# Q/K row transposes on the tensor engine moved to float32r operands through aliased SBUF views

A Trainium2 kernel in raw Bass, reviewed for correctness before it was run.

## The reference

~~~python
import numpy as np
import jax
import jax.numpy as jnp
def _softmax(x, axis=-1):
    return jax.nn.softmax(x, axis=axis)
def _gelu(x):
    return jax.nn.gelu(x, approximate=True)
def _silu(x):
    return jax.nn.silu(x)
def _sigmoid(x):
    return jax.nn.sigmoid(x)
def _layernorm(x, axis=-1, eps=1e-05):
    m = jnp.mean(x, axis=axis, keepdims=True)
    v = jnp.var(x, axis=axis, keepdims=True)
    return (x - m) / jnp.sqrt(v + eps)
def _scatter_add(tgt, idx, src, axis=0):
    return tgt.at[idx].add(src)
def _segment_sum(src, seg, n):
    return jax.ops.segment_sum(src, seg, n)
kernel_name = 'mk_adaln_d1_jaxref_r8_75536b'
def setup_inputs(seed: int=0):
    np.random.seed(seed)
    _w = jnp.asarray
    def _L0_attn_setup():
        import jax, jax.numpy as jnp
        import numpy as np
        B, S, E = (2, 256, 256)
        H, KV, D = (16, 4, 128)
        WIN = 128
        CAP = 50.0
        EPS = 1e-06
        def _rotate_half(x):
            x1, x2 = jnp.split(x, 2, axis=-1)
            return jnp.concatenate([-x2, x1], axis=-1)
        def _rope_tables(seq_len, head_dim):
            half = head_dim // 2
            inv_freq = 1.0 / 10000.0 ** (jnp.arange(0, half, dtype=jnp.float32) / half)
            angles = jnp.outer(jnp.arange(seq_len, dtype=jnp.float32), inv_freq)
            angles = jnp.concatenate([angles, angles], axis=-1)
            return (jnp.cos(angles)[None, :, None, :], jnp.sin(angles)[None, :, None, :])
        key = jax.random.key(seed)
        ks = jax.random.split(key, 5)
        return {'hidden_states': jax.random.normal(ks[0], (B, S, E), jnp.float32), 'wq': 0.02 * jax.random.normal(ks[1], (E, H * D), jnp.float32), 'wk': 0.02 * jax.random.normal(ks[2], (E, KV * D), jnp.float32), 'wv': 0.02 * jax.random.normal(ks[3], (E, KV * D), jnp.float32), 'wo': 0.02 * jax.random.normal(ks[4], (H * D, E), jnp.float32), 'query_scale': jnp.ones((D,), jnp.float32), 'key_scale': jnp.ones((D,), jnp.float32)}
    _L0_attn_in = _L0_attn_setup()
    def _L0_ffn_setup():
        import jax, jax.numpy as jnp
        import numpy as np
        import math
        GOLDEN_CENTER = 1.0 / math.e
        GOLDEN_LOWER = 0.5 - math.log(4.0 / 3.0)
        GOLDEN_UPPER = 0.5
        B, T, D = (4, 128, 256)
        E = 8
        F = 1024 // (E // 2)
        R = 64
        NL = 2
        def _router_weights(x, Wr, temperature):
            logits = jnp.einsum('btd,de->bte', x, Wr)
            inhibition = jax.nn.sigmoid(logits / temperature)
            in_zone = (inhibition >= GOLDEN_LOWER) & (inhibition <= GOLDEN_UPPER)
            distance = jnp.abs(inhibition - GOLDEN_CENTER)
            w = jnp.exp(-distance / 0.1) * in_zone.astype(x.dtype)
            wsum = w.sum(axis=-1, keepdims=True)
            no_expert = wsum < 1e-08
            fb = jnp.exp(-distance / 0.3)
            _, top2 = jax.lax.top_k(fb, 2)
            fb_mask = jax.nn.one_hot(top2, E, dtype=x.dtype).sum(axis=-2)
            fb_w = fb * fb_mask
            fb_w = fb_w / jnp.clip(fb_w.sum(axis=-1, keepdims=True), 1e-08)
            w = jnp.where(no_expert, fb_w, w)
            return w / jnp.clip(w.sum(axis=-1, keepdims=True), 1e-08)
        key = jax.random.key(seed)
        ks = jax.random.split(key, 13)
        s = 0.02
        x = jax.random.normal(ks[0], (B, T, D), dtype=jnp.float32)
        Wg = jax.random.normal(ks[1], (E, D, F), dtype=jnp.float32) * s
        Wu = jax.random.normal(ks[2], (E, D, F), dtype=jnp.float32) * s
        Wd = jax.random.normal(ks[3], (E, F, D), dtype=jnp.float32) * s
        Ga = jax.random.normal(ks[4], (NL, D, R), dtype=jnp.float32) * s
        Gb = jax.random.normal(ks[5], (NL, R, F), dtype=jnp.float32) * s
        Ua = jax.random.normal(ks[6], (NL, D, R), dtype=jnp.float32) * s
        Ub = jax.random.normal(ks[7], (NL, R, F), dtype=jnp.float32) * s
        Da = jax.random.normal(ks[8], (NL, F, R), dtype=jnp.float32) * s
        Db = jax.random.normal(ks[9], (NL, R, D), dtype=jnp.float32) * s
        Wr = jax.random.normal(ks[10], (D, E), dtype=jnp.float32) * s
        temperature = jnp.ones((1,), dtype=jnp.float32)
        return {'x': x, 'Wg': Wg, 'Wu': Wu, 'Wd': Wd, 'Ga': Ga, 'Gb': Gb, 'Ua': Ua, 'Ub': Ub, 'Da': Da, 'Db': Db, 'Wr': Wr, 'temperature': temperature}
    _L0_ffn_in = _L0_ffn_setup()
    _L0_c = _w((lambda *s: np.random.randn(*s).astype(np.float32) * 0.05)(8, 256))
    _L0_wmod = _w((lambda *s: np.random.randn(*s).astype(np.float32) * 0.05)(256, 6 * 256) * 256 ** (-0.5))
    _d = {'L0_attn_hidden_states': _L0_attn_in['hidden_states'], 'L0_attn_wq': _L0_attn_in['wq'], 'L0_attn_wk': _L0_attn_in['wk'], 'L0_attn_wv': _L0_attn_in['wv'], 'L0_attn_wo': _L0_attn_in['wo'], 'L0_attn_query_scale': _L0_attn_in['query_scale'], 'L0_attn_key_scale': _L0_attn_in['key_scale'], 'L0_ffn_Wg': _L0_ffn_in['Wg'], 'L0_ffn_Wu': _L0_ffn_in['Wu'], 'L0_ffn_Wd': _L0_ffn_in['Wd'], 'L0_ffn_Ga': _L0_ffn_in['Ga'], 'L0_ffn_Gb': _L0_ffn_in['Gb'], 'L0_ffn_Ua': _L0_ffn_in['Ua'], 'L0_ffn_Ub': _L0_ffn_in['Ub'], 'L0_ffn_Da': _L0_ffn_in['Da'], 'L0_ffn_Db': _L0_ffn_in['Db'], 'L0_ffn_Wr': _L0_ffn_in['Wr'], 'L0_ffn_temperature': _L0_ffn_in['temperature'], 'L0_c': _L0_c, 'L0_wmod': _L0_wmod}
    _x0 = _d['L0_attn_hidden_states']
    _d['L0_attn_hidden_states'] = jax.random.normal(jax.random.fold_in(jax.random.key(seed), 1), (8, 256, 256), dtype=_x0.dtype)
    del _x0
    return _d
def reference(L0_attn_hidden_states, L0_attn_wq, L0_attn_wk, L0_attn_wv, L0_attn_wo, L0_attn_query_scale, L0_attn_key_scale, L0_ffn_Wg, L0_ffn_Wu, L0_ffn_Wd, L0_ffn_Ga, L0_ffn_Gb, L0_ffn_Ua, L0_ffn_Ub, L0_ffn_Da, L0_ffn_Db, L0_ffn_Wr, L0_ffn_temperature, L0_c, L0_wmod):
    def _L0_attn_ref(hidden_states, wq, wk, wv, wo, query_scale, key_scale):
        import jax, jax.numpy as jnp
        import numpy as np
        B, S, E = (2, 256, 256)
        H, KV, D = (16, 4, 128)
        WIN = 128
        CAP = 50.0
        EPS = 1e-06
        def _rotate_half(x):
            x1, x2 = jnp.split(x, 2, axis=-1)
            return jnp.concatenate([-x2, x1], axis=-1)
        def _rope_tables(seq_len, head_dim):
            half = head_dim // 2
            inv_freq = 1.0 / 10000.0 ** (jnp.arange(0, half, dtype=jnp.float32) / half)
            angles = jnp.outer(jnp.arange(seq_len, dtype=jnp.float32), inv_freq)
            angles = jnp.concatenate([angles, angles], axis=-1)
            return (jnp.cos(angles)[None, :, None, :], jnp.sin(angles)[None, :, None, :])
        b, s, e = hidden_states.shape
        q = (hidden_states @ wq).reshape(b, s, H, D)
        k = (hidden_states @ wk).reshape(b, s, KV, D)
        v = (hidden_states @ wv).reshape(b, s, KV, D)
        cos, sin = _rope_tables(s, D)
        q = q * cos + _rotate_half(q) * sin
        k = k * cos + _rotate_half(k) * sin
        q = q / (jnp.linalg.norm(q, axis=-1, keepdims=True) + EPS) * query_scale
        k = k / (jnp.linalg.norm(k, axis=-1, keepdims=True) + EPS) * key_scale
        k = jnp.repeat(k, H // KV, axis=2)
        v = jnp.repeat(v, H // KV, axis=2)
        scale = 1.0 / np.sqrt(D).astype(np.float32)
        scores = jnp.einsum('bqhd,bkhd->bhqk', q, k) * scale
        scores = jnp.tanh(scores / CAP) * CAP
        pos = jnp.arange(s)
        win_mask = jnp.abs(pos[:, None] - pos[None, :]) <= WIN
        scores = jnp.where(win_mask[None, None], scores, -jnp.inf)
        attn = jax.nn.softmax(scores, axis=-1)
        out = jnp.einsum('bhqk,bkhd->bqhd', attn, v).reshape(b, s, H * D)
        return out @ wo
    def _L0_ffn_ref(x, Wg, Wu, Wd, Ga, Gb, Ua, Ub, Da, Db, Wr, temperature):
        import jax, jax.numpy as jnp
        import numpy as np
        import math
        GOLDEN_CENTER = 1.0 / math.e
        GOLDEN_LOWER = 0.5 - math.log(4.0 / 3.0)
        GOLDEN_UPPER = 0.5
        B, T, D = (4, 128, 256)
        E = 8
        F = 1024 // (E // 2)
        R = 64
        NL = 2
        def _router_weights(x, Wr, temperature):
            logits = jnp.einsum('btd,de->bte', x, Wr)
            inhibition = jax.nn.sigmoid(logits / temperature)
            in_zone = (inhibition >= GOLDEN_LOWER) & (inhibition <= GOLDEN_UPPER)
            distance = jnp.abs(inhibition - GOLDEN_CENTER)
            w = jnp.exp(-distance / 0.1) * in_zone.astype(x.dtype)
            wsum = w.sum(axis=-1, keepdims=True)
            no_expert = wsum < 1e-08
            fb = jnp.exp(-distance / 0.3)
            _, top2 = jax.lax.top_k(fb, 2)
            fb_mask = jax.nn.one_hot(top2, E, dtype=x.dtype).sum(axis=-2)
            fb_w = fb * fb_mask
            fb_w = fb_w / jnp.clip(fb_w.sum(axis=-1, keepdims=True), 1e-08)
            w = jnp.where(no_expert, fb_w, w)
            return w / jnp.clip(w.sum(axis=-1, keepdims=True), 1e-08)
        weights = _router_weights(x, Wr, temperature)
        gate = jnp.einsum('btd,edf->ebtf', x, Wg)
        up = jnp.einsum('btd,edf->ebtf', x, Wu)
        gate = gate.at[:NL].add(jnp.einsum('btd,edr,erf->ebtf', x, Ga, Gb))
        up = up.at[:NL].add(jnp.einsum('btd,edr,erf->ebtf', x, Ua, Ub))
        mid = jax.nn.silu(gate) * up
        out = jnp.einsum('ebtf,efd->ebtd', mid, Wd)
        out = out.at[:NL].add(jnp.einsum('ebtf,efr,erd->ebtd', mid[:NL], Da, Db))
        return jnp.einsum('bte,ebtd->btd', weights, out)
    x = L0_attn_hidden_states
    mod = (_silu(L0_c) @ L0_wmod).reshape(L0_c.shape[0], 6, 1, -1)
    sa, ca, ga, sb, cb, gb = (mod[:, 0], mod[:, 1], mod[:, 2], mod[:, 3], mod[:, 4], mod[:, 5])
    ga = (2 * (ga >= 0) - 1) * jnp.maximum(jnp.abs(ga), 0.25)
    gb = (2 * (gb >= 0) - 1) * jnp.maximum(jnp.abs(gb), 0.25)
    h = _layernorm(x, axis=-1) * (1 + ca) + sa
    x = x + ga * _L0_attn_ref(h, L0_attn_wq, L0_attn_wk, L0_attn_wv, L0_attn_wo, L0_attn_query_scale, L0_attn_key_scale)
    h = _layernorm(x, axis=-1) * (1 + cb) + sb
    x = x + gb * _L0_ffn_ref(h, L0_ffn_Wg, L0_ffn_Wu, L0_ffn_Wd, L0_ffn_Ga, L0_ffn_Gb, L0_ffn_Ua, L0_ffn_Ub, L0_ffn_Da, L0_ffn_Db, L0_ffn_Wr, L0_ffn_temperature)
    return x
_drawn_inputs = setup_inputs
def setup_inputs(seed=0):
    import zlib
    import numpy as np
    out = dict(_drawn_inputs(seed))
    spreads = {'L0_attn_query_scale': (1.0, 0.6), 'L0_attn_key_scale': (1.0, 0.6)}
    factors = {'L0_attn_wq': 8.0,
     'L0_attn_wk': 8.0,
     'L0_attn_wv': 8.0,
     'L0_attn_wo': 8.0,
     'L0_ffn_Wg': 8.0,
     'L0_ffn_Wu': 8.0,
     'L0_ffn_Wd': 8.0,
     'L0_ffn_Ga': 8.0,
     'L0_ffn_Gb': 8.0,
     'L0_ffn_Ua': 8.0,
     'L0_ffn_Ub': 8.0,
     'L0_ffn_Da': 8.0,
     'L0_ffn_Db': 8.0,
     'L0_ffn_Wr': 8.0,
     'L0_c': 8.0,
     'L0_wmod': 8.0}
    for name, (base, spread) in spreads.items():
        noise = np.random.default_rng([zlib.crc32(name.encode()), seed]).standard_normal(out[name].shape)
        drawn = base * np.exp(spread * noise) if base else spread * noise
        out[name] = jnp.asarray(drawn.astype(out[name].dtype))
    for name, factor in factors.items():
        out[name] = (out[name] * factor).astype(out[name].dtype)
    return out
~~~

## The kernel before

This version passed the check below.

Parts that the change does not touch are left out, as marked.

~~~python
from contextlib import ExitStack
import numpy as np
import concourse.bass as bass
from concourse import mybir
F32 = mybir.dt.float32
F32R = mybir.dt.float32r
ALU = mybir.AluOpType
ACT = mybir.ActivationFunctionType
AX_X = mybir.AxisListType.X
P = 128
B, S, E = 8, 256, 256
H, KV, D = 16, 4, 128
G = H // KV
WIN, CAP, EPS = 128, 50.0, 1e-6
LN_EPS = 1e-5
NE, F, R, NL = 8, 256, 64, 2
TT = S // P
KT = E // P
NT = B * TT
SLOTS = H // 2
QKV = (2 * KV + H) * D
CHUNK = 512
CHUNKS = QKV // CHUNK
CENTER = 1.0 / np.e
LOWER, UPPER = 0.5 - float(np.log(4.0 / 3.0)), 0.5
SCALE = 1.0 / float(np.sqrt(D)) / CAP
ORDER = (NL, NL + 1, *range(NL), *range(NL + 2, NE))
LOW = {e: n for e, n in enumerate(ORDER) if n < NL}
WK, WQ, WV = 0, (1, 2, 4, 5), 3
PROJ = [("k", 0, 0), ("k", 0, 1), ("q", 0, 0), ("q", 0, 1), ("v", 0, 0), ("q", 1, 0),
        ("q", 1, 1), ("v", 0, 1), ("q", 2, 0), ("q", 2, 1), ("q", 3, 0), ("q", 3, 1)]
NP = len(PROJ)
ROT = [u for u in PROJ if u[0] != "v"]
NR = len(ROT)
NQ = NR - TT
RING = 4
SLOT_PROJ = [[(0, 8)], [(0, 9), (0, 10)], [(0, 11)], [(1, 0), (1, 1)], [(1, 2)], [(1, 3), (1, 4)], [(1, 5)], [(1, 6), (1, 7)]]
SLOT_TURN = [[(0, 5)], [(0, 6)], [(0, 7)], [(0, 8), (0, 9)], [(1, 0)], [(1, 1), (1, 2)], [(1, 3)], [(1, 4)]]
ALL = B * SLOTS
FIRST, LAST = -3, ALL + 1
FIRST_PROJ = {-3: (0, 1), -2: (2, 3), -1: (4, 5), 0: (6, 7), 1: (8, 9), 2: (10, 11)}
FIRST_TURN = {-2: (0, 1), -1: (2, 3), 0: (4,), 1: (5,), 2: (6, 7), 3: (8, 9)}
LOADS = [("w", 0), ("w", 1), ("w", 3), ("w", 2), ("w", 4), ("w", 5), ("o", 0), ("o", 1), ("o", 2), ("o", 3)]
SLOT_SPLIT = {-3: [2], -2: [3], -1: [4], 0: [5], 1: [6], 3: [7], 5: [8], 7: [9]}
RAW_RING = 3
LATE = NT // 4 - 1
TILES = [(e, n) for e in range(2) for n in range(LATE)] + [(0, LATE), (1, LATE)] + [(e, n) for e in range(2, NE) for n in range(NT // 4)]
FIRST_OF = {e: min(m for m, tile in enumerate(TILES) if tile[0] == e) for e in range(NE)}
LAST_OF = {e: max(m for m, tile in enumerate(TILES) if tile[0] == e) for e in range(NE)}
SLOT_UP = {59: [0], 60: [1], 61: [2], 62: [3], 63: [4], 64: [5, 6], 65: [7]}
SLOT_DOWN = {61: [0], 62: [1], 63: [2], 64: [3], 65: [4, 5]}
NEXT = 4
SMOOTH = 14
SLOT_H2 = {56: [0], 57: [1], 59: [2, 4], 60: [3, 5], 63: [6]}
SLOT_EXPERT = {57: [(0, 0)], 58: [(0, 1)], 60: [(0, 2)], 62: [(1, 0), (1, 1)], 63: [(1, 2)]}
SLOT_ROUTE = {59: [0], 60: [1, 2]}
LATE_ROUTE = {NEXT + 1: [0], NEXT + 2: [1, 2]}
LOW_STEPS = {NEXT + 1: [0], NEXT + 2: [1, 2], NEXT + 4: [3], NEXT + 5: [4, 5]}
EXPERT_STEPS = {FIRST_OF[e] - 1 if e == 2 else FIRST_OF[e] - 2: [e] for e in range(2, NE)}
TOKENS = (slice(0, 4 * LATE), slice(4 * LATE, NT))
STEPS = 28
BATCH_OF_H2 = [b for s in sorted(SLOT_H2) for b in SLOT_H2[s]] + [B - 1]
SHARED = 60
def rot_of(p):
    return ROT.index(PROJ[p])
def live(s):
    return 0 <= s < ALL
def units_of(s):
    b, i = divmod(s, SLOTS)
    first = [(0, p) for p in FIRST_PROJ.get(s, ())]
    return first + [(b + later, p) for later, p in SLOT_PROJ[i] if 0 < b + later < B]
def turns_of(s):
    b, i = divmod(s, SLOTS)
    first = [(0, r) for r in FIRST_TURN.get(s, ())]
    return first + [(b + later, r) for later, r in SLOT_TURN[i] if 0 < b + later < B]
def turns_h(s):
    b, i = divmod(s, SLOTS)
    return i == 2 and 0 <= b < B - 1
def second(s, place):
    b, i = divmod(s, SLOTS)
    return b - 1 if i == place and 1 <= b < B else None
def turn_list():
    order = [(("h", 0), 0)]
    for s in range(FIRST, LAST + 1):
        here = [("o", s - 2)] if live(s - 2) else []
        here += [("h", s // SLOTS + 1)] if turns_h(s) else []
        here += [("r", b, r) for b, r in turns_of(s)]
        here += [("h2", second(s, 5))] if second(s, 5) is not None else []
        here += [("l", second(s, 6))] if second(s, 6) is not None else []
        for key in here:
            order.append((key, 0 if s > SHARED else (order[-1][1] + 1) % 2))
    return order + [(("h2", B - 1), 0), (("l", B - 1), 0)]
TURN_LIST = turn_list()
TURN = {key: n for n, (key, bank) in enumerate(TURN_LIST)}
def bank_of(key):
    return TURN_LIST[TURN[key]][1]
def before(n, bank):
    found = [key for key, used in TURN_LIST[:n] if used == bank]
    return found[-1] if found else None
def up_pair(g):
    return 0 if g < 2 * LATE else (g + 1) % 2
def down_bank(d):
    return 0 if d < 4 else d % 2
def last_with(kind, n):
    return max((g for g in range(n) if kind(g) == kind(n)), default=None)
def down_before(d):
    m, half = divmod(d, 2)
    return max((2 * w + half for w in range(m) if TILES[w][1] == TILES[m][1]), default=None)
def build(nc, a, out):
    ctx = ExitStack()
    at = [-(-nc.sbuf_base // 32) * 32]
    def place(name, shape, dt, offset):
        return nc.alloc_sbuf_tensor_at(name, shape, dt, offset=offset)
    def sb(name, shape, dt=F32):
        offset = at[0]
        at[0] += -(-4 * int(np.prod(shape[1:])) // 32) * 32
        return place(name, shape, dt, offset)
    def ps(name, shape):
        return ctx.enter_context(nc.psum_tensor(name, shape, F32))
    def sem(name):
        return ctx.enter_context(nc.semaphore(name))
    with ctx:
        x_all = sb("x_all", [P, NT, E])
        modc = sb("modc", [P, B, 8])
        ident = sb("ident", [P, P])
        powers = sb("powers", [P, 16])
        mv2 = sb("mv2", [P, NT, 2])
        veps2 = sb("veps2", [P, NT])
        rstd2 = sb("rstd2", [P, NT])
        wr = sb("wr", [P, KT, NE])
        temp = sb("temp", [P, 1])
        tri = sb("tri", [P, NE, NE])
        r_log = sb("r_log", [P, NT, NE])
        r_fb = sb("r_fb", [P, NT, NE])
        r_wf = sb("r_wf", [P, NT, NE])
        kcol = sb("kcol", [P, 1])
        stats2 = sb("stats2", [P, TT, 6])
        stats = sb("stats", [P, TT, 6])
        mv = sb("mv", [P, TT, 2])
        veps = sb("veps", [P, TT])
        rstd = sb("rstd", [P, TT])
        ssq = sb("ssq", [P, 2, 4])
        root = sb("root", [P, 2, 4])
        roote = sb("roote", [P, 2, 4])
        rnorm = sb("rnorm", [P, 2, 4])
        rden = sb("rden", [P, TT, 2])
        qks = sb("qks", [P, 2])
        cT = sb("cT", [P, KT, B])
        scT = sb("scT", [P, KT, B])
        wo_at = at[0]
        wo_hi = sb("wo_hi", [P, H, E], F32R)
        wo_lo = sb("wo_lo", [P, H, E], F32R)
        k_at = [0, 0]
        kT_hi, kT_lo, vaug = [None, None], [None, None], [None, None]
        for par in (1, 0):
            k_at[par] = at[0]
            kT_hi[par] = sb(f"kT_hi{par}", [P, TT, KV, P], F32R)
            kT_lo[par] = sb(f"kT_lo{par}", [P, TT, KV, P], F32R)
            vaug[par] = sb(f"vaug{par}", [P, TT, KV, D + 1])
        qT_at = at[0]
        qT_hi, qT_lo = [None, None], [None, None]
        for par in range(2):
            qT_hi[par] = sb(f"qT_hi{par}", [P, G, S], F32R)
            qT_lo[par] = sb(f"qT_lo{par}", [P, G, S], F32R)
        probs_at = at[0]
        probs = sb("probs", [P, 2, 2 * 2 * S])
        o_rows = sb("o_rows", [P, TT, 2, D])
        oT_hi = sb("oT_hi", [P, TT, 2, P], F32R)
        oT_lo = sb("oT_lo", [P, TT, 2, P], F32R)
        y_at = at[0]
        ygated = sb("ygated", [P, TT, E])
        gates_a = sb("gates_a", [P, 2, E])
        xn = sb("xn", [P, TT, E])
        w_at = at[0]
        w_hi = sb("w_hi", [P, CHUNKS, KT, CHUNK], F32R)
        w_lo = sb("w_lo", [P, CHUNKS, KT, CHUNK], F32R)
        prod_at = at[0]
        prod = sb("prod", [P, 2, 2, 4, D])
        rows_at = at[0]
        rows = sb("rows", [P, RING, 4, D])
        sq_at = at[0]
        sq = sb("sq", [P, 2, 4, D])
        h_hi = sb("h_hi", [P, KT, S], F32R)
        h_lo = sb("h_lo", [P, KT, S], F32R)
        hf_at = at[0]
        hf = sb("hf", [P, KT, S])
        cs = sb("cs", [P, TT, 2, D])
        raw_at = at[0]
        raw_e = sb("raw_e", [P, 2, 6, F])
        h2f_at = at[0]
        h2f = [sb(f"h2f{b}", [P, KT, S]) for b in range(4)]
        BLOCK, HALF = 4 * KT * CHUNK, 4 * 6 * F
        raw_p = place("raw_p", [P, CHUNKS, KT, CHUNK], F32, wo_at)
        spare = place("spare", [P, 4, 2 * E], F32, h2f_at)
        h2f += [place(f"h2f{b}", [P, KT, S], F32, raw_at + HALF + (b - 4) * BLOCK // 2) for b in (4, 5)]
        h2f += [place("h2f6", [P, KT, S], F32, w_at + 4 * BLOCK + HALF), place("h2f7", [P, KT, S], F32, probs_at)]
        h2_hi = [place(f"h2_hi{n}", [P, KT, 2 * S], F32R, w_at + n * BLOCK) for n in range(4)]
        h2_lo = [place(f"h2_lo{n}", [P, KT, 2 * S], F32R, w_at + (CHUNKS + n) * BLOCK) for n in range(4)]
        we_hi = [place("we_hi0", [P, 6, F], F32R, k_at[0]), place("we_hi1", [P, 6, F], F32R, w_at + 4 * BLOCK)]
        we_lo = [place("we_lo0", [P, 6, F], F32R, k_at[0] + HALF), place("we_lo1", [P, 6, F], F32R, w_at + (CHUNKS + 4) * BLOCK)]
        silu = place("silu", [P, 2, 2 * S], F32, prod_at)
        mid = place("mid", [P, 2, 2 * S], F32, prod_at + 4 * 4 * S)
        mid_hi = place("mid_hi", [P, 2, 2, 2 * S], F32R, rows_at)
        mid_lo = place("mid_lo", [P, 2, 2, 2 * S], F32R, sq_at)
        acc = [place(f"acc{n}", [P, 4, E], F32, offset) for n, offset in enumerate((hf_at, qT_at, qT_at + 4 * 4 * E, k_at[1]))]
        r_at = w_at + (CHUNKS + 4) * BLOCK + HALF
        r_a, r_b, r_c, r_w = (place(f"r_{v}", [P, NT, NE], F32, r_at + n * 4 * NT * NE) for n, v in enumerate("abcw"))
        EARLY = 4 * LATE
        r_gt = [place("r_gt0", [P, EARLY, NE, NE], F32, rows_at + BLOCK), place("r_gt1", [P, 4, NE, NE], F32, probs_at + BLOCK)]
        r_eq = [place("r_eq0", [P, EARLY, NE, NE], F32, sq_at + BLOCK), place("r_eq1", [P, 4, NE, NE], F32, probs_at + BLOCK + 1024)]
        r_s = [place("r_s0", [P, 8, NT], F32, y_at), place("r_s1", [P, 8, NT], F32, probs_at + BLOCK + 2048)]
        lowA = place("lowA", [R, NL, 3, E], F32, wo_at)
        lowB = place("lowB", [R, NL, 3, E], F32, wo_at + 4 * NL * 3 * E)
        gates_b = place("gates_b", [P, B, E], F32, wo_at + 4 * H * E)
        raw_o = raw_e[:].rearrange("p a m f -> p (a m f)").rearrange("p (r k n) -> p r k n", r=RAW_RING, k=KT)
        def raw_w(c):
            kind, n = LOADS[c]
            return raw_p[:, n] if kind == "w" else raw_o[:, n % RAW_RING]
        wmod_sb = x_all[:, TT:TT + 6 * KT, :].rearrange("p (k j) e -> p k (j e)", k=KT)
        grow, gabs, gsgn, gfin = (spare[0:B, n, :] for n in range(4))
        gates_dram = nc.dram_tensor("gate_rows_dram", (B, 2 * E), F32, kind="Internal").ap()
        ps_proj = ps("ps_proj", [P, 2, 512])
        ps_turn = ps("ps_turn", [P, 2, 512])
        ps_s = ps("ps_s", [P, 2, 512])
        ps_o = ps("ps_o", [P, 512])
        ps_y = ps("ps_y", [P, 512])
        ps_g = [ps_proj[:, 0, :], ps_s[:, 0, :]]
        ps_u = [ps_proj[:, 1, :], ps_s[:, 1, :]]
        ps_d = [ps_turn[:, 1, :], ps_o[:]]
        x_in = [sem("x_first"), sem("x_rest")]
        raw_in = [sem(f"raw_in{n}") for n in range(len(LOADS))]
        expert_in = [sem("expert_in0"), sem("expert_in1")]
        wmod_in = [sem("wmod_first"), sem("wmod_rest")]
        ident_in = sem("ident_in")
        zeroed = sem("zeroed")
        powers_in = sem("powers_in")
        cs_in = sem("cs_in")
        qks_in = sem("qks_in")
        low_in = sem("low_in")
        out_done = sem("out_done")
        silu_c = sem("silu_c")
        mod_cols = sem("mod_cols")
        mod_rows = sem("mod_rows")
        mod_ready = sem("mod_ready")
        gate_rows = sem("gate_rows")
        gates_out = sem("gates_out")
        gates_in = [sem("gates_in0"), sem("gates_in1")]
        gates_b_in = sem("gates_b_in")
        c_in = sem("c_in")
        prologue_done = sem("prologue_done")
        w_hi_done = sem("w_hi_done")
        w_lo_done = sem("w_lo_done")
        ln_dve = sem("ln_dve")
        veps_done = sem("veps_done")
        ln_rstd = sem("ln_rstd")
        ln_done = sem("ln_done")
        h_turned = sem("h_turned")
        h_mod = sem("h_mod")
        h_hi_done = sem("h_hi_done")
        h_split = sem("h_split")
        proj_ready = sem("proj_ready")
        square_ready = sem("square_ready")
        summed = sem("summed")
        rotated = sem("rotated")
        root_ready = sem("root_ready")
        eps_added = sem("eps_added")
        rnorm_ready = sem("rnorm_ready")
        rot_sum = sem("rot_sum")
        rows_ready = sem("rows_ready")
        rope_turned = sem("rope_turned")
        v_ready = sem("v_ready")
# ... lines 272 to 318 left out
        def _(sp):
            sp.dma_start(wmod_sb[:, :, 0:2 * E], a["wmod"][:, :, 0:2 * E]).then_inc(wmod_in[0], 16)
            for c in range(2):
                sp.dma_start(raw_w(c), a["wqkv"][:, LOADS[c][1]]).then_inc(raw_in[c], 16)
            sp.dma_start(ident[:], a["ident"]).then_inc(ident_in, 16)
            sp.dma_start(cs[:], a["cs"]).then_inc(cs_in, 16)
            for c in range(2, CHUNKS):
                sp.dma_start(raw_w(c), a["wqkv"][:, LOADS[c][1]]).then_inc(raw_in[c], 16)
                if c == 3:
                    sp.dma_start(wmod_sb[:, :, 2 * E:], a["wmod"][:, :, 2 * E:]).then_inc(wmod_in[1], 16)
            for c in range(CHUNKS, CHUNKS + RAW_RING):
                sp.dma_start(raw_w(c), a["wo"][:, LOADS[c][1]]).then_inc(raw_in[c], 16)
            sp.wait_ge(mod_rows, 1)
            sp.dma_start(x_all[:, TT:NT, :], a["x"][:, TT:NT, :]).then_inc(x_in[1], 16)
            sp.dma_start(wr[:], a["wr"]).then_inc(small_in, 16)
            sp.dma_start(tri[:], a["tri"]).then_inc(small_in, 16)
            sp.dma_start(temp[:], a["temp"]).then_inc(small_in, 16)
            sp.wait_ge(w_lo_done, CHUNKS + 1)
            sp.dma_start(raw_w(CHUNKS + RAW_RING), a["wo"][:, RAW_RING]).then_inc(raw_in[CHUNKS + RAW_RING], 16)
            sp.wait_ge(gate_rows, 5)
            sp.dma_start(gates_dram, gfin).then_inc(gates_out, 16)
            sp.wait_ge(gates_out, 16)
            def gate(b):
                sp.dma_start(gates_a[:, b % 2, :], gates_dram[b, 0:E].unsqueeze(0).broadcast_to([P, E])).then_inc(gates_in[b % 2], 16)
            def expert(e):
                sp.dma_start(raw_e[:, e % 2], a["we"][:, e]).then_inc(expert_in[e % 2], 16)
            gate(0)
            gate(1)
            sp.wait_ge(w_lo_done, len(LOADS))
            expert(0)
            for b in range(2, B):
                sp.wait_ge(y_gated, b - 1)
                gate(b)
            sp.wait_ge(h2_split, 1 + max(BATCH_OF_H2.index(b) for b in (4, 5)))
            expert(1)
            sp.wait_ge(we_split, 3)
            expert(2)
            sp.wait_ge(y_ready, B)
            sp.dma_start(lowA[:], a["lowA"]).then_inc(low_in, 16)
            sp.dma_start(lowB[:], a["lowB"]).then_inc(low_in, 16)
            sp.dma_start(gates_b[:], gates_dram[:, E:2 * E].unsqueeze(0).broadcast_to([P, B, E])).then_inc(gates_b_in, 16)
            for e in range(3, NE):
                sp.wait_ge(we_split, 3 * (e - 1))
                expert(e)
            for n in range(4):
                sp.wait_ge(final_add, n + 1)
                sp.dma_start(out[:, 4 * n:4 * n + 4, :], acc[n][:]).then_inc(out_done, 16)
            sp.wait_ge(out_done, 64)
        @block.tensor
        def _(pe):
            def three(dst, hi, lo, w_h, w_l, first, last):
                pe.matmul(dst, hi, w_h, start=first, stop=False, skip_group_check=True)
                pe.matmul(dst, hi, w_l, start=False, stop=False, skip_group_check=True)
                return pe.matmul(dst, lo, w_h, start=False, stop=last, skip_group_check=True)
            def modulation_columns(dst, blocks):
                for j, block_of in enumerate(blocks):
                    for et in range(KT):
                        for k in range(KT):
                            at = block_of * E + et * P
                            mm = pe.matmul(dst[:, (2 * j + et) * B:(2 * j + et + 1) * B], wmod_sb[:, k, at:at + P],
                                           scT[:, k, :], start=(j == 0 and et == 0 and k == 0), stop=(k == KT - 1),
                                           skip_group_check=True)
                mm.then_inc(mod_cols, 1)
            def bank_free(n, bank):
                key = before(n, bank)
                if key is None:
                    return
                kind, *of = key
                if kind == "h":
                    pe.wait_ge(h_mod, 2 * of[0] + 2)
                elif kind == "h2":
                    pe.wait_ge(h2_mod, 2 * of[0] + 2)
                elif kind == "l":
                    pe.wait_ge(logits_read, of[0] + 1)
                elif kind == "o":
                    pe.wait_ge(o_split, of[0] + 1)
                elif of[1] < TT:
                    pe.wait_ge(k_split, TT * of[0] + of[1] + 1)
                else:
                    pe.wait_ge(q_split, NQ * of[0] + of[1] - TT + 1)
            def turn_h(b):
                bank = bank_of(("h", b))
                if b == 0:
                    pe.wait_ge(ident_in, 16)
                bank_free(TURN[("h", b)], bank)
                pe.wait_ge(ln_done, 2 * b + 2)
                for k in range(KT):
                    for t in range(TT):
                        mm = pe.transpose(ps_turn[:, bank, k * S + t * P:k * S + (t + 1) * P], xn[:, t, k * P:(k + 1) * P], ident[:])
                mm.then_inc(h_turned, 1)
            def turn_rows(b, r):
                bank = bank_of(("r", b, r))
                bank_free(TURN[("r", b, r)], bank)
                pe.wait_ge(rows_ready, NR * b + r + 1)
                for i in range(4):
                    mm = pe.transpose(ps_turn[:, bank, i * P:(i + 1) * P], rows[:, (NR * b + r) % RING, i, :], ident[:])
                mm.then_inc(rope_turned, 1)
            def turn_o(s):
                bank = bank_of(("o", s))
                bank_free(TURN[("o", s)], bank)
                pe.wait_ge(o_rows_ready, TT * s + TT)
                for t in range(TT):
                    for h in range(2):
                        mm = pe.transpose(ps_turn[:, bank, (2 * t + h) * P:(2 * t + h + 1) * P], o_rows[:, t, h, :], ident[:])
                mm.then_inc(o_turned, 1)
            def project(b, p):
                kind, g, t = PROJ[p]
                u = NP * b + p
                if u >= 2:
                    b2, p2 = divmod(u - 2, NP)
                    if PROJ[p2][0] == "v":
                        pe.wait_ge(v_ready, TT * b2 + PROJ[p2][2] + 1)
                    else:
                        pe.wait_ge(rotated, NR * b2 + rot_of(p2) + 1)
                pe.wait_ge(h_split, b + 1)
                c = WK if kind == "k" else WV if kind == "v" else WQ[g]
                if b == 0:
                    pe.wait_ge(w_lo_done, LOADS.index(("w", c)) + 1)
                for k in range(KT):
                    mm = three(ps_proj[:, u % 2, :], h_hi[:, k, t * P:(t + 1) * P], h_lo[:, k, t * P:(t + 1) * P],
                               w_hi[:, c, k, :], w_lo[:, c, k, :], k == 0, k == KT - 1)
                mm.then_inc(proj_ready, 1)
            def scores(s):
                b, i = divmod(s, SLOTS)
                g, pair = divmod(i, 2)
                pe.wait_ge(q_split, NQ * b + 2 + 2 * g)
                pe.wait_ge(k_split, TT * b + TT)
                if s:
                    pe.wait_ge(exp_done, s)
                for t in range(TT):
                    q = slice(2 * pair, 2 * pair + 2)
                    mm = three(ps_s[:, t, :], kT_hi[b % 2][:, t, g, :], kT_lo[b % 2][:, t, g, :],
                               qT_hi[g % 2][:, q, :].rearrange("p h s -> p (h s)"),
                               qT_lo[g % 2][:, q, :].rearrange("p h s -> p (h s)"), True, True)
                mm.then_inc(scores_ready, 1)
            def weighted(s, t):
                b, i = divmod(s, SLOTS)
                pe.wait_ge(masked, 2 * s + 2)
                if s or t:
                    pe.wait_ge(o_rows_ready, TT * s + t)
                if i == 0:
                    pe.wait_ge(v_ready, TT * b + TT)
                if s == 0 and t == 0:
                    pe.wait_ge(mod_ready, 4)
                for h in range(2):
                    for k in range(TT):
                        at = (2 * k + h) * S + t * P
                        mm = pe.matmul(ps_o[:, h * (D + 1):(h + 1) * (D + 1)], probs[:, s % 2, at:at + P],
                                       vaug[b % 2][:, k, i // 2, :], start=(h == 0 and k == 0), stop=(k == TT - 1),
                                       skip_group_check=True)
                mm.then_inc(pv_ready, 1)
            def out_proj(s):
                b, pair = divmod(s, SLOTS)
                pe.wait_ge(o_split, s + 1)
                if pair == 0:
                    pe.wait_ge(y_gated, b) if b else pe.wait_ge(gate_rows, 1)
                if b == 0:
                    pe.wait_ge(w_lo_done, LOADS.index(("o", pair // 2)) + 1)
                for t in range(TT):
                    for h in range(2):
                        mm = three(ps_y[:, t * E:(t + 1) * E], oT_hi[:, t, h, :], oT_lo[:, t, h, :],
                                   wo_hi[:, 2 * pair + h, :], wo_lo[:, 2 * pair + h, :],
                                   pair == 0 and t == 0 and h == 0, pair == SLOTS - 1 and h == 1)
                if pair == SLOTS - 1:
                    mm.then_inc(y_ready, 1)
            def turn_h2(b):
                bank = bank_of(("h2", b))
                bank_free(TURN[("h2", b)], bank)
                pe.wait_ge(ln2_done, TT * b + TT)
                for k in range(KT):
                    for t in range(TT):
                        mm = pe.transpose(ps_turn[:, bank, k * S + t * P:k * S + (t + 1) * P], xn[:, t, k * P:(k + 1) * P], ident[:])
                mm.then_inc(h2_turned, 1)
            def router_logits(b):
                bank = bank_of(("l", b))
                bank_free(TURN[("l", b)], bank)
                pe.wait_ge(h2_mod, 2 * b + 2)
                pe.wait_ge(small_in, 48)
                for t in range(TT):
                    for k in range(KT):
                        mm = pe.matmul(ps_turn[:, bank, t * NE:(t + 1) * NE], h2f[b][:, k, t * P:(t + 1) * P], wr[:, k, :],
                                       start=(t == 0 and k == 0), stop=(k == KT - 1), skip_group_check=True)
                mm.then_inc(logits_ready, 1)
            def up(g):
                m, f = divmod(g, 2)
                e, n = TILES[m]
# ... lines 505 to 511 left out
                elif pair == 0:
                    pe.wait_ge(rotated, NR * B)
                else:
                    pe.wait_ge(exp_done, ALL)
                for dst, w0 in ((ps_g[pair], 0), (ps_u[pair], 2)):
                    for k in range(KT):
                        mm = three(dst, we_hi[e % 2][:, w0 + k, f * P:(f + 1) * P], we_lo[e % 2][:, w0 + k, f * P:(f + 1) * P],
                                   h2_hi[n][:, k, :], h2_lo[n][:, k, :], k == 0, k == KT - 1)
                    mm.then_inc(gu_ready, 1)
            def down(d):
                m, half = divmod(d, 2)
# ... lines 523 to 532 left out
                for t in range(2):
                    at_t = slice((2 * half + t) * P, (2 * half + t + 1) * P)
                    for f in range(2):
                        mm = three(ps_d[bank][:, t * E:(t + 1) * E], mid_hi[:, m % 2, f, at_t], mid_lo[:, m % 2, f, at_t],
                                   we_hi[e % 2][:, 4 + f, :], we_lo[e % 2][:, 4 + f, :], t == 0 and f == 0, f == 1)
                mm.then_inc(down_ready, 1)
            def low_rank(i):
                e, m3 = divmod(i, 3)
# ... lines 541 to 547 left out
                for k in range(KT):
                    mm = pe.matmul((ps_y[:], ps_turn[:, 0, :])[i % 2][:, k * F:(k + 1) * F], lowA[:, e, m3, k * P:(k + 1) * P],
                                   lowB[:, e, m3, :], start=(k == 0), stop=True, skip_group_check=True)
                mm.then_inc(low_ready, 1)
            def slot(s):
                units, turns = units_of(s), turns_of(s)
# ... lines 554 to 597 left out
            for j, block_of in enumerate((2, 5)):
                for k in range(KT):
                    mm = pe.matmul(ps_y[0:B, j * E:(j + 1) * E], scT[:, k, :],
                                   wmod_sb[:, k, block_of * E:(block_of + 1) * E],
                                   start=(j == 0 and k == 0), stop=(k == KT - 1), skip_group_check=True)
            mm.then_inc(mod_rows, 1)
            pe.wait_ge(mod_ready, 2)
            for s in range(FIRST + 1, LAST + 1):
# ... lines 606 to 622 left out
        def _(act):
# ... lines 624 to 636 left out
            def modulate(b):
# ... lines 638 to 641 left out
                for k in range(KT):
                    act.activation(hf[:, k, :], ps_turn[:, bank, k * S:(k + 1) * S], ACT.Identity,
                                   bias=modc[:, b, k:k + 1], scale=modc[:, b, 2 + k:3 + k]).then_inc(h_mod, 1)
            def h_head(b):
# ... lines 646 to 649 left out
            def square(b, p):
# ... lines 651 to 660 left out
                else:
                    n = NR * b + rot_of(p)
                    if n >= 2:
                        act.wait_ge(summed, n - 1)
                    act.activation(sq[:, n % 2].rearrange("p h d -> p (h d)"), ps_proj[:, u % 2, :], ACT.Square).then_inc(square_ready, 1)
            def k_head(b, r):
                bank = bank_of(("r", b, r))
                act.wait_ge(rope_turned, NR * b + r + 1)
                if b == 0:
                    act.wait_ge(prologue_done, 1)
                if b >= 2:
                    act.wait_ge(scores_ready, SLOTS * (b - 1))
                act.activation(kT_hi[b % 2][:, r], ps_turn[:, bank, :].rearrange("p (h q) -> p h q", h=KV), ACT.Copy,
                               scale=kcol[:, 0:1]).then_inc(k_hi, 1)
            def q_head(b, r):
                kind, g, t = ROT[r]
                bank = bank_of(("r", b, r))
                act.wait_ge(rope_turned, NR * b + r + 1)
                if (group := 4 * b + g) >= 2:
                    act.wait_ge(scores_ready, 2 * group - 2)
                act.activation(qT_hi[g % 2][:, :, t * P:(t + 1) * P], ps_turn[:, bank, :].rearrange("p (h q) -> p h q", h=4),
                               ACT.Copy).then_inc(q_hi, 1)
            def turned(b, r):
# ... lines 684 to 695 left out
            def o_head(s):
                bank = bank_of(("o", s))
                act.wait_ge(o_turned, s + 1)
                act.activation(oT_hi[:].rearrange("p t h q -> p (t h q)"), ps_turn[:, bank, :], ACT.Copy).then_inc(o_hi, 1)
            def modulate2(b):
                bank = bank_of(("h2", b))
# ... lines 702 to 704 left out
                for k in range(KT):
                    act.activation(h2f[b][:, k, :], ps_turn[:, bank, k * S:(k + 1) * S], ACT.Identity,
                                   bias=modc[:, b, 4 + k:5 + k], scale=modc[:, b, 6 + k:7 + k]).then_inc(h2_mod, 1)
            def h2_head(b):
# ... lines 709 to 821 left out
        def _(dve):
# ... lines 823 to 851 left out
            def rotate(b, p):
                if PROJ[p][0] == "v":
                    return
                n = NR * b + rot_of(p)
                t = PROJ[p][2]
                src = ps_proj[:, (NP * b + p) % 2, :].rearrange("p (h d) -> p h d", h=4).unsqueeze(1).broadcast_to([P, 2, 4, D])
# ... lines 858 to 866 left out
            def inverse(b, p):
                if PROJ[p][0] == "v":
                    return
                n = NR * b + rot_of(p)
                dve.wait_ge(eps_added, n + 1)
                dve.reciprocal(rnorm[:, n % 2, :], roote[:, n % 2, :]).then_inc(rnorm_ready, 1)
            def turned_tail(b, r):
                kind, g, t = ROT[r]
                bank = bank_of(("r", b, r))
                src = ps_turn[:, bank, :].rearrange("p (h q) -> p h q", h=4)
                if kind == "k":
                    dve.wait_ge(k_hi, TT * b + r + 1)
# ... lines 879 to 893 left out
            def o_tail(s):
                bank = bank_of(("o", s))
                dve.wait_ge(o_hi, s + 1)
                dve.tensor_tensor(oT_lo[:].rearrange("p t h q -> p (t h q)"), ps_turn[:, bank, :],
                                  oT_hi[:].rearrange("p t h q -> p (t h q)"), ALU.subtract).then_inc(o_split, 1)
            def residual(b):
# ... lines 900 to 928 left out
            def read_logits(b):
                bank = bank_of(("l", b))
                dve.wait_ge(logits_ready, b + 1)
                dve.tensor_copy(r_log[:, TT * b:TT * b + TT, :],
                                ps_turn[:, bank, 0:TT * NE].rearrange("p (t e) -> p t e", e=NE)).then_inc(logits_read, 1)
            def h2_tail(b):
                cols = slice(b % 2 * S, (b % 2 + 1) * S)
                dve.wait_ge(h2_hi_done, 1 + BATCH_OF_H2.index(b))
                dve.tensor_tensor(h2_lo[b // 2][:, :, cols], h2f[b][:], h2_hi[b // 2][:, :, cols], ALU.subtract).then_inc(h2_split, 1)
            def fold(i):
# ... lines 939 to 942 left out
                dve.wait_ge(low_ready, i + 1)
                dve.tensor_tensor(raw_e[:, e % 2, sl, :], (ps_y[:], ps_turn[:, 0, :])[i % 2].rearrange("p (k f) -> p k f", k=2),
                                  raw_e[:, e % 2, sl, :], ALU.add).then_inc(we_added, 1)
            def split_e(e, m3):
# ... lines 947 to 995 left out
            def route(part, stage):
# ... lines 997 to 1020 left out
                else:
# ... lines 1022 to 1027 left out
                    if part == 0:
                        dve.wait_ge(rope_turned, NR * B)
                    step(dve.tensor_tensor(gt[:], fb_j, fb_e, ALU.is_gt))
                    step(dve.tensor_tensor(eq[:], fb_j, fb_e, ALU.is_equal))
# ... lines 1032 to 1139 left out
        def _(pool):
# ... lines 1141 to 1153 left out
            def norm_of(b, p):
                if PROJ[p][0] == "v":
                    return
                n = NR * b + rot_of(p)
                pool.wait_ge(summed, n + 1)
                if n >= 2:
# ... lines 1160 to 1163 left out
            def unit_rows(b, p):
                if PROJ[p][0] == "v":
                    return
                n = NR * b + rot_of(p)
                turned = prod[:, n % 2, 1].rearrange("p h (a d) -> p h a d", a=2)[:, :, ::-1, :]
                whole = prod[:, n % 2, 0].rearrange("p h (a d) -> p h a d", a=2)
# ... lines 1170 to 1172 left out
                pool.wait_ge(rnorm_ready, n + 1)
                if n >= RING:
                    pool.wait_ge(rope_turned, n + 1 - RING)
                pool.tensor_tensor(rows[:, n % RING], prod[:, n % 2, 0], rnorm[:, n % 2, :].unsqueeze(2).broadcast_to([P, 4, D]),
                                   ALU.mult).then_inc(rows_ready, 1)
            def apply_mask(s):
                cross = [probs[:, s % 2, at:at + 2 * S].rearrange("p (h q) -> p h q", h=2) for at in (0, 2 * S)]
                pool.wait_ge(exp_done, s + 1)
                late, early = cross[0][:, :, P:S], cross[1][:, :, 0:P]
# ... lines 1182 to 1210 left out
def tables():
# ... lines 1212 to 1221 left out
    return {
        "cs": np.ascontiguousarray(np.stack([cos, sin], axis=1).reshape(TT, P, 2, D).transpose(1, 0, 2, 3)),
        "powers": powers, "tri": tri, "ident": np.eye(P, dtype=np.float32),
    }
def kernel(**inputs):
# ... lines 1227 to 1251 left out
    aps = {n[3:]: nc.dram_tensor(n, x.shape, mybir.dt.from_np(x.dtype), kind="ExternalInput").ap() for n, x in arrays.items()}
    out = nc.dram_tensor("out", (P, NT, E), F32, kind="ExternalOutput").ap()
# ... lines 1254 to 1257 left out
~~~

## The change

After rotation and normalisation, the q and k rows are turned four 128×128 blocks at a time on the tensor engine, so that the score matmuls can contract over the head dimension. The change issues those turns with float32r operands instead of float32. It adds float32r views `rows_r` and `ident_r` at the addresses of `rows` and `ident`, and views the PSUM destination as float32r so that input and output types agree. All synchronisation and the later hi/lo split stay as they were.

~~~diff
--- before.py
+++ after.py
@@ -121,8 +121,9 @@
         return ctx.enter_context(nc.semaphore(name))
     with ctx:
         x_all = sb("x_all", [P, NT, E])
         modc = sb("modc", [P, B, 8])
+        ident_at = at[0]
         ident = sb("ident", [P, P])
         powers = sb("powers", [P, 16])
         mv2 = sb("mv2", [P, NT, 2])
         veps2 = sb("veps2", [P, NT])
@@ -177,8 +178,10 @@
         prod_at = at[0]
         prod = sb("prod", [P, 2, 2, 4, D])
         rows_at = at[0]
         rows = sb("rows", [P, RING, 4, D])
+        rows_r = place("rows_r", [P, RING, 4, D], F32R, rows_at)
+        ident_r = place("ident_r", [P, P], F32R, ident_at)
         sq_at = at[0]
         sq = sb("sq", [P, 2, 4, D])
         h_hi = sb("h_hi", [P, KT, S], F32R)
         h_lo = sb("h_lo", [P, KT, S], F32R)
@@ -410,9 +413,9 @@
                 bank = bank_of(("r", b, r))
                 bank_free(TURN[("r", b, r)], bank)
                 pe.wait_ge(rows_ready, NR * b + r + 1)
                 for i in range(4):
-                    mm = pe.transpose(ps_turn[:, bank, i * P:(i + 1) * P], rows[:, (NR * b + r) % RING, i, :], ident[:])
+                    mm = pe.transpose(ps_turn[:, bank, i * P:(i + 1) * P].bitcast(F32R), rows_r[:, (NR * b + r) % RING, i, :], ident_r[:])
                 mm.then_inc(rope_turned, 1)
             def turn_o(s):
                 bank = bank_of(("o", s))
                 bank_free(TURN[("o", s)], bank)
~~~

## The check

The check is the build for the chip, then a run in the instruction-level simulator with its race detector on. The run must end, and the outputs must be finite and agree with the reference within bounds. The ways it can end:

A. it passes
B. a data race: two accesses to the same memory (SBUF, PSUM or DRAM) that nothing orders, a PSUM bank conflict among them
C. a semaphore race: a wait that different increments can meet, or an increment or clear that is not ordered with a wait and can change what the wait sees
D. deadlock or hang: instructions wait on each other for ever, whether the build finds the cycle, the simulator stops, or the run times out
E. NaN or inf turns up in an output or on the way
F. wrong values: finite, but they differ from the reference by more than the check allows
G. a read of memory that was never written or still holds another tile's data, or an access out of bounds
H. the build refuses the kernel: no space, an operand or instruction that the hardware rules do not allow, or a check of the builder such as low-precision accumulation
I. the chip stops the program with an error

## The review, before the run

**Operand legality and the type of the producer (least trusted).** `rows_r` and `ident_r` have no writer under their own names. `rows` is written as F32 by `pool.tensor_tensor(rows[:, n % RING], ...)`, and `ident` by a plain F32 DMA. Every other float32r operand visible here, such as `kT_hi`, `qT_hi`, `oT_hi` and `h_hi`, is allocated as F32R and written in that type. A build that demands float32r producers could refuse the new pair. The aliases are separate tensors, so a check that follows a tensor's own writers finds no F32 writer. A check by address, or one that objects to a tensor without a writer, would object. No visible line closes this.

**Output type.** The Trainium skill's PSUM page says that trn2 transposes write the input dtype uncast. `ps_turn[...].bitcast(F32R)` makes output and input types equal, and both matmul operands are now F32R. The element stays 4 bytes, so the 512-column output still fills exactly one 2 KiB bank. No new narrow-write rule applies.

**Addresses.** `ident_at = at[0]` is taken directly before `sb("ident", ...)`, which uses that same `at[0]`. `rows_at` is taken directly before `rows`. Shapes match: `[P, RING, 4, D]` and `[P, P]`. `place` does not advance `at[0]`, so `sq_at` and every later offset are unchanged. No new space is needed.

**Initialised bytes.** The bytes read are those the Pool and the DMA wrote, provided the simulator tracks bytes rather than names. The kernel already reuses addresses under many names, for example `raw_p` at `wo_at` and `mid_hi` at `rows_at`. However, the visible lines contain no earlier case of writing through one name and reading through another.

**Order, Pool write to PE read.** `pe.wait_ge(rows_ready, NR * b + r + 1)` precedes the four turns, and the Pool increments once per unit. NR is 10, so there are 80 increments over eight batches and the waits run from 1 to 80. This is unchanged.

**Ring reuse.** The Pool waits `rope_turned >= n + 1 - RING` before it overwrites slot `n % 4`. At n = 4 it needs 1, which is the turn of n = 0. `rope_turned` is raised on the last of four transposes, and PE matmuls complete in order. Safe.

**Later tenants of the bytes.** `r_gt[0]` lies at `rows_at + BLOCK`, which is 4096 bytes in and so covers ring slots 2 and 3. Its first use waits `rope_turned >= NR * B` = 80. `mid_hi` also starts at `rows_at`; its guards are left out but untouched.

**Identity.** `turn_h(0)` waits `ident_in >= 16` on the PE before any row turn, and PE program order carries it. The values 1.0 and 0.0 are exact in any rounding. `turn_h` and `turn_o` still use `ident` as F32.

**PSUM bank.** `bank_free` and `bank_of` are unchanged. Readers wait `rope_turned`, then raise `k_split` or `q_split`, which the next turn in that bank waits for. No new collision arises.

**Numerics.** If the turn moves bits, nothing changes. Suppose it rounds at a relative 2^-12 instead. Unit q and k with lognormal scales give scores near 0.18 / 11.3 = 0.016, so a score moves by about 2e-6. Averaging over about 190 keys with v near 2.56 moves each attention element by roughly 4e-7. The sum through `wo` multiplies by sqrt(2048) × 0.16, about 7.2, and the gate is mostly 0.25. The residual then moves by under 1e-6.

A router threshold needs a logit within a few 1e-6 of the edge. With 16384 logits of spread about 2.6, the expected flips are a few hundredths. The hi/lo split after the turn still reproduces whatever was turned. Wrong values are unlikely.

**NaN or hang.** No arithmetic, wait or increment was added.

Chances: A 0.60, B 0.02, C 0.01, D 0.01, E 0.01, F 0.06, G 0.04, H 0.24, I 0.01

Forecast: A

## The result

The version read memory that it had not written, or went out of bounds.

~~~text
RuntimeError: Attempt to read data for sbuf tensor ident_r_100 (id: 57) accessed memory that's potentially conflicting with
  - ident_51 (line 113, 
~~~

## Why

The fault is the new tensor `ident_r = place("ident_r", [P, P], F32R, ident_at)`, together with its use in `turn_rows`. Each `place` call is `nc.alloc_sbuf_tensor_at`, so it makes a separate tensor at the given offset. It does not make a view of `rows` or `ident`.

Nothing printed writes either new tensor. The identity arrives by `sp.dma_start(ident[:], a["ident"])`, under the name `ident`. The rows are written by `pool.tensor_tensor(rows[:, n % RING], ...)`, under the name `rows`.

The order of events is short. The DMA fills `ident`, so its bytes belong to that tensor. `turn_h` reads them as `ident[:]`, which agrees. Then `turn_rows` issues `pe.transpose(..., rows_r[...], ident_r[:])`, the only printed reader of `ident_r`. The simulator finds that the bytes read under `ident_r` conflict with `ident`; by the printed code, `ident_r` itself has never been written. It stops with "Attempt to read data for sbuf tensor ident_r_100 (id: 57) accessed memory that's potentially conflicting with" `ident_51`. By `FIRST_TURN`, the earliest row turn is batch 0, r = 0, but the message names no trip.

Ordering has no part in it. `pe.wait_ge(ident_in, 16)` and `pe.wait_ge(rows_ready, NR * b + r + 1)` stand as before. The addresses are also right, since `ident_at` and `rows_at` are taken directly before the tensors they alias. The objection is to which tensor the read names.

The kernel's other overlays whose writers are printed do not meet this. `raw_p`, `lowA`, `lowB` and `gates_b` are filled by DMA under their own names. `h2f` and `h2_lo` are written under their own names by an activation and a subtraction. Where the kernel wants the same bytes in another shape, it takes a view of the same tensor: `wmod_sb` is a slice of `x_all`, and `raw_o` a rearrangement of `raw_e`.

No repair is shown. One that would answer this read, not run, is to drop `ident_at`, `rows_r` and `ident_r` and read through views: `rows[:, (NR * b + r) % RING, i, :].bitcast(F32R)` and `ident[:].bitcast(F32R)`. The change already applies `.bitcast(F32R)` to `ps_turn`, and the printed part of the message raises nothing against that view. The same bytes are read either way, so this repair corrects the bookkeeping and not the data. Going back to the float32 transpose is known to pass.

Three things stay open. The message is cut off, so it does not show whether `rows_r` would be reported next. It is not shown whether the build accepts a float32r view of a tensor written as float32; the aliases may have hidden that question. It is also not shown whether a float32r transpose reproduces its input closely enough for the output bounds.

## On a chip

By the code, the fault itself should do no harm on a chip: both names give the same address, and `ident_in` and `rows_ready` order the writes before the reads. The Trainium skill's SBUF page describes an operand as a start address with steps and counts, so a tensor's name plays no part there. Nothing shown settles the accuracy of the float32r transpose on a chip.

## The review in hindsight

The review found the decisive fact and wrote it down: "`rows_r` and `ident_r` have no writer under their own names." It took that as a risk of a build refusal (H, 0.24) and gave G only 0.04.

The step that went wrong is "The bytes read are those the Pool and the DMA wrote, provided the simulator tracks bytes rather than names." That proviso was the whole question, and it was left open. The next sentences weakened the only support for it: address reuse such as `raw_p` was offered as comfort, then "the visible lines contain no earlier case of writing through one name and reading through another."

The code gave the warning. The printed writers of `raw_p`, `lowA`, `lowB`, `gates_b`, `h2f` and `h2_lo` all use the overlay's own name. For the same bytes in another form, the kernel uses a view (`wmod_sb`, `raw_o`, and the new `.bitcast(F32R)`). The passing version was therefore no evidence that reads through an alias are allowed.

The checks of addresses, waits, ring reuse and banks are not contradicted by the result, though a run that stopped at this read does not confirm them.

## What to carry to other kernels

When a change places a second tensor over an existing one, look for a write under the new name before the first read under it. If there is none, the simulator can refuse the read although the address is right and semaphores order the data. To reinterpret a dtype, prefer a view of the original tensor to a new allocation at the same offset. Overlays that are rewritten under their own name are no precedent for an overlay that is only read.
